# A change to a kernel

A Trainium2 kernel in raw Bass. Each change is traced through the code before it is run; then its result is given, and at the end why.

## The inputs

From the reference program:

~~~python
kernel_name = 'mk_adj_preln_d2_adj_512_702b9b'
_drawn_inputs = setup_inputs
def setup_inputs(seed: int = 0):
    np.random.seed(seed)
    _w = jnp.asarray
    def _rec_inputs():
        import jax
        import jax.numpy as jnp
        _gk = jax.random.key(seed)
        x = -0.0002928 + 1 * jax.random.normal(jax.random.fold_in(_gk, 1), (4096, 512), jnp.float32)
        _w = (1.0 + jnp.arange(4096, dtype=jnp.float32)) ** -0.5
        _w = _w / _w.mean()
        _pij = jnp.clip(0.00195312 * _w[:, None] * _w[None, :], 0.0, 1.0)
        _a = jax.random.uniform(jax.random.fold_in(_gk, 2), (4096, 4096)) < _pij
        _af = _a.astype(jnp.float32)
        adj = _af
        return x, adj
    x, adj = _rec_inputs()
    def _L0_gnn_setup():
        import jax, jax.numpy as jnp
        import numpy as np
        N = 8192
        D_IN = 512
        D_OUT = 512
        NEG_BIG = -9000000000000000.0
        key = jax.random.key(seed)
        kx, ka, kw, kb, kn, ke = jax.random.split(key, 6)
        x = jax.random.normal(kx, (N, D_IN), dtype=jnp.float32)
        adj = (jax.random.uniform(ka, (N, N)) > 0.9).astype(jnp.float32)
        stdv = 1.0 / np.sqrt(D_OUT)
        weight = jax.random.uniform(kw, (D_IN, D_OUT), minval=-stdv, maxval=stdv, dtype=jnp.float32)
        bias = jax.random.uniform(kb, (D_OUT,), minval=-stdv, maxval=stdv, dtype=jnp.float32)
        node_w = jax.random.uniform(kn, (D_IN, 1), minval=-1.0, maxval=1.0, dtype=jnp.float32)
        stdv_e = 1.0 / np.sqrt(D_IN)
        edge_w = jax.random.uniform(ke, (D_IN, D_IN), minval=-stdv_e, maxval=stdv_e, dtype=jnp.float32)
        return {'x': x, 'adj': adj, 'weight': weight, 'bias': bias, 'node_w': node_w, 'edge_w': edge_w}
    _L0_gnn_all = _L0_gnn_setup()
    _L0_gnn_in = {k: v for k, v in _L0_gnn_all.items() if k in ('weight', 'bias', 'node_w', 'edge_w', )}
    del _L0_gnn_all
    def _L1_gnn_setup():
        import jax, jax.numpy as jnp
        import numpy as np
        key = jax.random.key(seed)
        k1, k2, k3 = jax.random.split(key, 3)
        N, D_in, D_out = (8192, 512, 512)
        features = jax.random.normal(k1, (N, D_in), dtype=jnp.float32)
        adj = jax.random.uniform(k2, (N, N), dtype=jnp.float32)
        limit = float(np.sqrt(6.0 / (D_in + D_out)))
        weight = jax.random.uniform(k3, (D_in, D_out), dtype=jnp.float32, minval=-limit, maxval=limit)
        return {'features': features, 'adj': adj, 'weight': weight}
    _L1_gnn_all = _L1_gnn_setup()
    _L1_gnn_in = {k: v for k, v in _L1_gnn_all.items() if k in ('weight', )}
    del _L1_gnn_all
    return {
        "x": x,
        "adj": adj,
        "L0_gnn_weight": _L0_gnn_in["weight"],
        "L0_gnn_bias": _L0_gnn_in["bias"],
        "L0_gnn_node_w": _L0_gnn_in["node_w"],
        "L0_gnn_edge_w": _L0_gnn_in["edge_w"],
        "L1_gnn_weight": _L1_gnn_in["weight"],
    }
def setup_inputs(seed=0):
    import zlib
    import numpy as np
    out = dict(_drawn_inputs(seed))
    spreads = {}
    factors = {'L0_gnn_weight': 29.767, 'L0_gnn_node_w': 28.863, 'L0_gnn_edge_w': 35.327}
    for name, (base, spread) in spreads.items():
        noise = np.random.default_rng([zlib.crc32(name.encode()), seed]).standard_normal(out[name].shape)
        drawn = base * np.exp(spread * noise) if base else spread * noise
        out[name] = jnp.asarray(drawn.astype(out[name].dtype))
    for name, factor in factors.items():
        out[name] = (out[name] * factor).astype(out[name].dtype)
    return out
~~~

## The kernel

This version passes the check below. Parts that the changes do not touch are left out, as marked.

~~~python
import functools
from contextlib import ExitStack
import concourse.bass as bass
from concourse import mybir
import numpy as np
P = 128
N, D = 4096, 512
TILES = N // P
KD = D // P
CW = 512
CHUNKS = N // CW
BPC = CW // P
GT = 4
GROUPS = TILES // GT
EPS = 1e-5
NEG_BIG = -9000000000000000.0
H_SCALE = 64.0
W_SCALE = 64.0
G_SCALE = 8.0
S_SCALE = 16.0
P_SCALE = 256.0
Y_SCALE = 64.0
E_SCALE = G_SCALE * G_SCALE
SUPER = CW // P
SUPERS = TILES // SUPER
RING = 3
HALF = N // 2
QW = 1024
QUARTERS = N // QW
EXP_PARTS = ((0, 1), (1, 2), (2, 4), (4, 8))
SCORE_BANKS = 3
STAGE, RAW, MOVED = 0, 3, 4
SLOTS = [[STAGE, STAGE + 1, STAGE + 2]] * 6 + [[STAGE, STAGE + 1, STAGE + 2, MOVED + 1],
         [STAGE, STAGE + 1, STAGE + 2, MOVED + 1, RAW, MOVED]]
MASKED_EARLY = 4
EARLY = TILES // 2
LATE_HALVES = 2 * (TILES - EARLY)
MIRRORED_TO = 5
def computed(i, c):
    R = i // SUPER
    return sum(CHUNKS - r // SUPER for r in range(i)) + c - R
def computed_at(n):
    i = 0
    while n >= CHUNKS - i // SUPER:
        n -= CHUNKS - i // SUPER
        i += 1
    return i, n + i // SUPER
def mirrored(i):
    return i % SUPER if i // SUPER <= MIRRORED_TO else 0
def first_moved(i):
    R = i // SUPER
    return R if R <= MIRRORED_TO and i % SUPER < SUPER - 1 else R + 1
def moved(i, c):
    return sum(CHUNKS - first_moved(r) for r in range(i)) + c - first_moved(i)
def is_moved(i, c):
    return c >= first_moved(i)
def moved_blocks(i, c):
    return range(i % SUPER + 1 if c == i // SUPER else 0, BPC)
def moved_total():
    return moved(TILES, first_moved(TILES))
def moved_slot(m):
    return m % 2 if MOVED + 1 not in SLOTS[moved_at(m) // SUPER] else 0
def moved_at(m):
    return next(i for i in range(TILES) if moved(i + 1, first_moved(i + 1)) > m)
def moved_before(m):
    return sum(moved_slot(k) == moved_slot(m) for k in range(m))
H1_AFTER = 5
@functools.lru_cache(None)
def stages():
    turns = []
    for i in range(TILES):
        for c in range(CHUNKS):
            turns.append((i, c))
            if c == H1_AFTER and i >= 2:
                turns.append((i - 2, "h1"))
    turns += [(TILES - 2, "h1"), (TILES - 1, "h1")]
    used, holds, found = {}, {}, {}
    for n, turn in enumerate(turns):
        row = turn[0] if turn[1] != "h1" else min(turn[0] + 2, TILES - 1)
        slots = SLOTS[row // SUPER]
        slot = min(slots, key=lambda k: (used.get(k, -1), slots.index(k)))
        found[turn] = (slot, holds.get(slot))
        used[slot], holds[slot] = n, turn
    return found
def place(j):
    return j % SUPER * CHUNKS + j // SUPER
def exp_count(i, c):
    return i * len(EXP_PARTS) + 1 + next(g for g, (a, b) in enumerate(EXP_PARTS) if a <= c < b)
def wait_from(engine, semaphore, value):
    if isinstance(value, int) and value <= 0:
        return
    engine.wait_ge(semaphore, value)
def build_program(nc, x, adj, weight, bias, node_w, edge_w, weight1, out):
    f32, f16, bf16 = mybir.dt.float32, mybir.dt.float16, mybir.dt.bfloat16
    ALU, ACT, AX = mybir.AluOpType, mybir.ActivationFunctionType, mybir.AxisListType
    adj_16_dram = nc.dram_tensor("adj_16_scratch", (TILES, P, 2 * N), bf16, kind="Internal").ap()[:, :, 0:N]
    scores_dram = nc.dram_tensor("scores_scratch", (TILES, P, N), f32, kind="Internal").ap()
    x1_dram = nc.dram_tensor("x1_scratch", (TILES, P, D), f32, kind="Internal").ap()
    x_groups = x.rearrange("(g t p) d -> g p t d", t=GT, p=P)
    x_tiles = x.rearrange("(t p) d -> t p d", p=P)
    adj_tiles = adj.rearrange("(t p) n -> t p n", p=P)
    out_tiles = out.rearrange("(t p) d -> t p d", p=P)
    with ExitStack() as ctx:
        def sb(name, shape, dt):
            return ctx.enter_context(nc.sbuf_tensor(name, shape, dt))
        def sem(name):
            return ctx.enter_context(nc.semaphore(name))
        gT_hi = sb("gT_hi", [P, KD, N], f16)
        gT_lo = sb("gT_lo", [P, KD, N], f16)
        s_hi = sb("s_hi", [P, TILES, D], f16)
        s_lo = sb("s_lo", [P, TILES, D], f16)
        probs = sb("probs", [P, N], f32)
        arena = sb("arena", [P, 5, 4096], bf16)
        w1_hl = sb("w1_hl", [P, 2, KD, D], f16)
        shared = sb("shared", [P, 8192], f16)
        x_sb = sb("x_sb", [P, D], f32)
        scoresT_sb = sb("scoresT_sb", [P, 2, BPC, P], f32)
        h1_sb = sb("h1_sb", [P, D], f32)
        h1T = sb("h1T", [P, 2, KD, P], f16)
        bias_sb = sb("bias_sb", [P, D], f32)
        ident = sb("ident", [P, P], f32)
        ones = sb("ones", [P, P], f32)
        half = sb("half", [P, GT], f32)
        logits = sb("logits", [P, TILES], f32)
        node_att = sb("node_att", [P, TILES], f32)
        node_col = sb("node_col", [P, 1], f32)
        node_neg = sb("node_neg", [P, 1], f32)
        node_sum = sb("node_sum", [P, 1], f32)
# ... lines 129 to 156 left out
        pT = arena[:, 3:5].rearrange("p a n -> p (a n)").bitcast(f16).rearrange(
            "p (c h b n) -> p c h b n", c=CHUNKS, h=2, b=BPC)
        w_hl = arena[:, 4].bitcast(f16).rearrange("p (h k n) -> p h k n", h=2, k=KD)
        hT = [a.rearrange("p (h k n) -> p h k n", h=2, k=KD)
# ... lines 161 to 181 left out
        banks = ctx.enter_context(nc.psum_tensor("banks", [P, 8, 512], f32))
# ... lines 183 to 274 left out
        def _(sp):
# ... lines 276 to 291 left out
            def load_adj(n):
                wait_from(sp, probs_made, (n - RING + 1) * (CHUNKS // 2))
                sp.dma_start(ring[n % RING], adj_tiles[n // 2, :, n % 2 * HALF:(n % 2 + 1) * HALF]).then_inc(ring_in[n % RING], 16)
            def load_x(i):
                sp.dma_start(x_sb[:, :], x_tiles[i]).then_inc(x_in, 16)
# ... lines 297 to 303 left out
            def load_scores(i, c):
                if i % SUPER == 0:
                    for r in range(c * SUPER, (c + 1) * SUPER):
                        m = moved(r, i // SUPER)
                        sp.wait_ge(scoresT_out[moved_slot(m)], (moved_before(m) + 1) * 16)
                sp.wait_ge(pT_lo_made, (i - 1) * CHUNKS + c + 1)
                sp.dma_start(probs[:, c * CW:(c + 1) * CW], scores_dram[i, :, c * CW:(c + 1) * CW]).then_inc(loaded_in[c], 16)
            def load_mirror(i):
                c = i // SUPER
                for r in range(c * SUPER, i):
                    m = moved(r, c)
                    sp.wait_ge(scoresT_out[moved_slot(m)], (moved_before(m) + 1) * 16)
                sp.wait_ge(pT_lo_made, (i - 1) * CHUNKS + c + 1)
                width = mirrored(i) * P
                sp.dma_start(probs[:, c * CW:c * CW + width], scores_dram[i, :, c * CW:c * CW + width]).then_inc(mirror_in, 16)
            def transpose_probs(i, c):
                n = i * CHUNKS + c
                sp.wait_ge(pT_lo_made, n + 1)
                if n == 0:
                    sp.wait_ge(s_done, TILES)
                wait_from(sp, att_done, n - CHUNKS + 1)
                sp.dma_start_transpose(pT[:, c].rearrange("p h b n -> p (h b) n"),
                                       stage[stages()[i, c][0]].rearrange("p h n -> p (h n)")).then_inc(pT_in[c], 16)
            def transpose_h1(i):
                sp.wait_ge(h1_lo_made, i + 1)
                wait_from(sp, y_done, i)
                sp.dma_start_transpose(h1T[:, :, :, :].rearrange("p h k n -> p (h k) n"),
                                       stage[stages()[i, "h1"][0]].rearrange("p h n -> p (h n)")).then_inc(h1T_in, 16)
            def store_x1(i):
                sp.wait_ge(x1_made, i + 1)
                sp.dma_start(x1_dram[i], x_sb[:, :]).then_inc(x1_out, 16)
            def next_x(i):
                sp.wait_ge(x1_out, i * 16)
                sp.wait_ge(h1_made, i)
                load_x(i)
            def store_adj(i, q):
                sp.wait_ge(adj_16_made, i * QUARTERS + q + 1)
                sp.dma_start(adj_16_dram[i, :, q * QW:(q + 1) * QW], adj_16[:, q % 2]).then_inc(adj_16_out[q % 2], 16)
            def store_scoresT(i, c):
                m = moved(i, c)
                sp.wait_ge(scoresT_made, m + 1)
                b = moved_blocks(i, c)[0]
                sp.dma_start(scores_dram[c * BPC + b:(c + 1) * BPC, :, i * P:(i + 1) * P].rearrange("b p n -> p b n"),
                              scoresT_sb[:, moved_slot(m), b:BPC]).then_inc(scoresT_out[moved_slot(m)], 16)
            def step(i):
                if i >= 2:
                    store_x1(i - 2)
                if 0 < i < EARLY:
                    store_adj(i, 3)
                for c in range(first_moved(i) if i != 1 else 3, CHUNKS):
                    store_scoresT(i, c)
                for c in range(CHUNKS):
                    transpose_probs(i, c)
                    if c == H1_AFTER and i >= 2:
                        transpose_h1(i - 2)
                    if i == 0 and c in (3, 4, 5):
                        store_scoresT(1, c - 3)
                    if i + 1 < EARLY and c in (3, 5, 7):
                        store_adj(i + 1, (c - 3) // 2)
                    if i + 1 < TILES and c < (i + 1) // SUPER:
                        load_scores(i + 1, c)
                    if mirrored(i + 1) and c == (i + 1) // SUPER:
                        load_mirror(i + 1)
                    if c == 2 and 2 * i + 3 < 2 * TILES:
                        load_adj(2 * i + 3)
                    if c == 6 and 2 * i + 4 < 2 * TILES:
                        load_adj(2 * i + 4)
                    if c == 4 and i >= 2:
                        next_x(i - 1)
            for q in range(QUARTERS):
                store_adj(0, q)
            for i in range(TILES):
                step(i)
            def load_adjT(G, t, slot, arrived):
                sp.dma_start_transpose(adjT_grp[slot][t].rearrange("p (j n) -> p j n", n=P),
                                       adj_16_dram[G * GT + t]).then_inc(arrived, 16)
            def load_x1(G, slot):
                sp.dma_start(x1_grp[:, slot], x1_dram[G * GT:(G + 1) * GT].rearrange("t p d -> p t d")).then_inc(x1_in[slot], 16)
            store_x1(TILES - 2)
            for sl in range(2):
                sp.wait_ge(adj_16_out[sl], EARLY * 2 * 16)
            sp.wait_ge(probs_made, TILES * CHUNKS)
            load_adjT(0, 0, 0, adjT_in_first[0])
            load_adjT(0, 1, 0, adjT_in_first[1])
            transpose_h1(TILES - 2)
            next_x(TILES - 1)
            load_adjT(0, 2, 0, adjT_in_first[2])
            sp.wait_ge(att_done, TILES * CHUNKS - CHUNKS // 2)
            load_adjT(0, 3, 0, adjT_in_first[3])
            transpose_h1(TILES - 1)
            store_x1(TILES - 1)
            sp.wait_ge(att_done, TILES * CHUNKS)
            for t in range(GT):
                load_adjT(1, t, 1, adjT_in[1])
            sp.wait_ge(x1_out, TILES * 16)
            load_x1(0, 0)
            load_x1(1, 1)
            def load_late(n):
                if n >= 2:
                    sp.wait_ge(odd_made, 2 * EARLY + n - 1)
                    sp.wait_ge(late_16_made, n - 1)
                sp.dma_start(late_adj[n % 2], adj_tiles[EARLY + n // 2, :, n % 2 * HALF:(n % 2 + 1) * HALF]).then_inc(late_in[n % 2], 16)
            def store_late(n):
                sp.wait_ge(late_16_made, n + 1)
                sp.dma_start(adj_16_dram[EARLY + n // 2, :, n % 2 * HALF:(n % 2 + 1) * HALF], late_16[:, n % 2]).then_inc(late_16_out[n % 2], 16)
            def group(G, slot, ahead):
                for t in range(GT):
                    if ahead:
                        sp.wait_ge(z_done, G * GT + t + 1)
                        if (G + 2) * GT >= EARLY:
                            for sl in range(2):
# ... lines 415 to 456 left out
            def rough_of(i):
                pool.wait_ge(var_made, i + 1 + GROUPS)
                nc.gpsimd.tensor_tensor(rough[:, 0:1], var_eps[:, 0:1], half[:, 0:1], ALU.pow).then_inc(rough_made, 1)
            def add_bias(i):
                pool.wait_ge(x_in, i * 16 + 16)
                nc.gpsimd.tensor_tensor(x_sb[:, :], x_sb[:, :], bias_sb[:, :], ALU.add).then_inc(xb_made, 1)
# ... lines 463 to 468 left out
        def _(act):
            def hi_of_weight(to, src, arrived):
                act.wait_ge(arrived, 16)
                nc.scalar.activation(to, src, ACT.Copy, scale=W_SCALE).then_inc(w_hi_made, 1)
            hi_of_weight(edge_hl[:, 0].rearrange("p k n -> p (k n)"), stage_edge, edge_in)
            def hT_hi(g, k, slot):
                act.wait_ge(hT_done, g * KD + k + 1)
                if slot == 2 and k == 0:
                    act.wait_ge(logits_made, (GROUPS - 1) * GT)
                wait_from(act, s_done, (g - 1) * GT)
                nc.scalar.activation(hT[slot][:, 0, k], hT_ps[k % 2], ACT.Relu).then_inc(hT_hi_made, 1)
            def s_hi_of(j, t):
                act.wait_ge(s_done, j + 1)
                nc.scalar.activation(s_hi[:, bass.ds(j, 1)].rearrange("p o d -> p (o d)"), s_ps[t % 2],
                                     ACT.Copy, scale=S_SCALE / (H_SCALE * W_SCALE)).then_inc(s_hi_made, 1)
            def project(g, ahead, supports=True):
                first = isinstance(g, int) and g == 0
                for m in range(KD):
                    if ahead is not None and not first:
                        hT_hi(g + 1, m, ahead)
                    act.wait_ge(g_done, g * KD + m + 1)
                    nc.scalar.activation(gT_hi[:, m, bass.ds(g * CW, CW)], g_ps[m % 2], ACT.Copy,
                                         scale=G_SCALE / (H_SCALE * W_SCALE)).then_inc(g_hi_made, 1)
                for t in range(GT if supports else 0):
                    if first:
                        hT_hi(1, t, 1)
                    s_hi_of(g * GT + t, t)
# ... lines 496 to 506 left out
            def cast_adj(i, q):
                n = 2 * i + q // 2
                act.wait_ge(ring_in[n % RING], (n // RING + 1) * 16)
                wait_from(act, penalty_made, i * QUARTERS + q - 1)
                wait_from(act, adj_16_out[q % 2], min(2 * i + q // 2, 2 * EARLY) * 16)
                nc.scalar.activation(adj_16[:, q % 2], ring[n % RING][:, q % 2 * QW:(q % 2 + 1) * QW], ACT.Copy).then_inc(adj_16_made, 1)
            def exp_part(i, g):
                a, b = EXP_PARTS[g]
                piece = probs[:, a * CW:b * CW]
                act.wait_ge(max_step, i * 2 + 2)
                nc.scalar.activation(piece, piece, ACT.Exp, bias=neg_max[:, :], scale=1.0 / E_SCALE,
                                     accum_out=chunk_sum[:, i % 2, g:g + 1]).then_inc(exp_made, 1)
            def raw_of(i, c):
                act.wait_ge(masked, i * CHUNKS + c + 1)
                m = moved(i, c)
                wait_from(act, scoresT_done, m)
                a = moved_blocks(i, c)[0] * P
                nc.scalar.activation(raw[:, a:CW], score_ps[computed(i, c) % SCORE_BANKS][:, a:CW],
                                     ACT.Copy).then_inc(raw_made, 1)
            def copy_scoresT(i, c):
                m = moved(i, c)
                act.wait_ge(scoresT_done, m + 1)
                wait_from(act, scoresT_out[moved_slot(m)], moved_before(m) * 16)
                b = moved_blocks(i, c)[0]
                nc.scalar.activation(scoresT_sb[:, moved_slot(m), b:BPC].rearrange("p b n -> p (b n)"),
                                     scoresT_ps[m % 2][:, b * P:CW], ACT.Copy).then_inc(scoresT_made, 1)
            def stage_free(i, c):
                slot, before = stages()[i, c]
                row = i if c != "h1" else i + 2
                if before is None:
                    if slot == RAW:
                        act.wait_ge(scoresT_done, moved_total())
                    if slot in (MOVED, MOVED + 1):
                        act.wait_ge(scoresT_out[slot - MOVED],
                                    16 * sum(moved_slot(m) == slot - MOVED for m in range(moved(row, first_moved(row)))))
                elif before[1] == "h1":
                    act.wait_ge(h1T_in, (before[0] + 1) * 16)
                else:
                    act.wait_ge(pT_in[before[1]], (before[0] + 1) * 16)
                return slot
            def p_hi_of(i, c):
                n = i * CHUNKS + c
                act.wait_ge(probs_made, n + 1)
                slot = stage_free(i, c)
                nc.scalar.activation(stage[slot][:, 0], probs[:, c * CW:(c + 1) * CW], ACT.Copy,
                                     scale=P_SCALE).then_inc(pT_hi_made, 1)
            def h1_hi_of(i):
                act.wait_ge(h1_made, i + 1)
                slot = stage_free(i, "h1")
                nc.scalar.activation(stage[slot][:, 0], h1_sb[:, :], ACT.Relu).then_inc(h1_hi_made, 1)
            def y_hi_of(i):
                act.wait_ge(y_done, i + 1)
                act.wait_ge(score_done, computed(i // SUPER * SUPER + SUPER - 1, CHUNKS - 1) + 1)
                nc.scalar.activation(y_hi[:, place(i)], y_ps, ACT.Copy,
                                     scale=Y_SCALE / (H_SCALE * W_SCALE)).then_inc(y_hi_made, 1)
            def step(i):
                R = i // SUPER
                for c in range(first_moved(i) if i != 1 else BPC, CHUNKS):
                    raw_of(i, c)
                    if c > first_moved(i):
                        copy_scoresT(i, c - 1)
                    if i == 0 and c % 2:
                        s_hi_of((GROUPS - 1) * GT + c // 2, c // 2)
                    if i == 0 and c == 4:
                        act.wait_ge(node_step, 4)
                        nc.scalar.activation(node_att[:, :], logits[:, :], ACT.Exp, bias=node_neg[:, :], scale=1.0 / H_SCALE,
                                             accum_out=node_sum[:, :]).then_inc(node_exp_made, 1)
                exp_part(i, 0)
                exp_part(i, 1)
                if R < CHUNKS - 1:
                    copy_scoresT(i, CHUNKS - 1)
                exp_part(i, 2)
                if i == 0:
                    cast_adj(1, 0)
                p_hi_of(i, 0)
                exp_part(i, 3)
                if i == 0:
                    cast_adj(1, 1)
                p_hi_of(i, 1)
                if 0 < i < TILES - 1:
                    cast_adj(i + 1, 0)
                if i == 0:
                    raw_of(1, 0)
                p_hi_of(i, 2)
                if i == 0:
                    raw_of(1, 1)
                    copy_scoresT(1, 0)
                p_hi_of(i, 3)
                if i == 0:
                    raw_of(1, 2)
                    copy_scoresT(1, 1)
                if 0 < i < TILES - 1:
                    cast_adj(i + 1, 1)
                p_hi_of(i, 4)
                if i == 0:
                    raw_of(1, 3)
                    copy_scoresT(1, 2)
                if i >= 3:
                    y_hi_of(i - 3)
                p_hi_of(i, 5)
                if i >= 2:
                    h1_hi_of(i - 2)
                p_hi_of(i, 6)
                if i + 1 < TILES:
                    cast_adj(i + 1, 2)
                p_hi_of(i, 7)
                if i + 1 < TILES:
                    cast_adj(i + 1, 3)
            act.wait_ge(g_done, GROUPS * KD)
            for q in range(QUARTERS):
                cast_adj(0, q)
            for i in range(TILES):
                step(i)
            y_hi_of(TILES - 3)
            h1_hi_of(TILES - 2)
            y_hi_of(TILES - 2)
            h1_hi_of(TILES - 1)
            y_hi_of(TILES - 1)
            def cast_late(n):
                act.wait_ge(late_in[n % 2], (n // 2 + 1) * 16)
                wait_from(act, late_16_out[n % 2], n // 2 * 16)
                nc.scalar.activation(late_16[:, n % 2], late_adj[n % 2], ACT.Copy).then_inc(late_16_made, 1)
            for G in range(GROUPS):
                if G >= 2:
                    act.wait_ge(out_stored[G % 2], G // 2 * GT * 16)
                for t in range(GT):
                    act.wait_ge(z_done, G * GT + t + 1)
                    nc.scalar.activation(out_grp[:, G % 2, t], banks[:, G % 2 * GT + t, :], ACT.Relu,
                                         scale=1.0 / Y_SCALE).then_inc(relu_made, 1)
                    for n in range(2 * (G * GT + t), 2 * (G * GT + t) + 2):
                        if n < LATE_HALVES:
                            cast_late(n)
            act.wait_ge(odd_count_made, 1)
            with act.If(act.value_load(odd_count[0:1, 0:1]) > 0):
                with act.Fori(0, TILES) as i:
                    for c in range(CHUNKS):
                        if c == 0:
                            act.wait_ge(exact_z_done, i)
                        act.wait_ge(exact_adjT_done, i * CHUNKS + c + 1)
                        nc.scalar.activation(exact_adjT[:, c * CW:(c + 1) * CW], banks[:, c % 2, :],
                                             ACT.Copy).then_inc(exact_adjT_made, 1)
                    act.wait_ge(exact_z_done, i + 1)
                    act.wait_ge(exact_stored, i * 16)
                    nc.scalar.activation(exact_out, banks[:, 2, :], ACT.Relu, scale=1.0 / Y_SCALE).then_inc(exact_relu_made, 1)
            with act.Else():
                act.wait_ge(odd_count_made, 1)
        @block.vector
        def _(dve):
            def lo_of(to, src, scale, hi, made):
                nc.vector.scalar_tensor_tensor(out=to, in0=src, scalar=scale, in1=hi,
                                               op0=ALU.mult, op1=ALU.subtract).then_inc(made, 1)
            def newton_step(n, width):
                nc.vector.tensor_tensor(newton[:, 0:width], rough[:, 0:width], rough[:, 0:width], ALU.mult).then_inc(stats_made, 1)
                dve.wait_ge(stats_made, n + 1)
                nc.vector.tensor_tensor(newton[:, 0:width], newton[:, 0:width], var_eps[:, 0:width], ALU.mult).then_inc(stats_made, 1)
                dve.wait_ge(stats_made, n + 2)
                nc.vector.tensor_scalar(newton[:, 0:width], newton[:, 0:width], -0.5 * H_SCALE, 1.5 * H_SCALE,
                                        ALU.mult, ALU.add).then_inc(stats_made, 1)
                dve.wait_ge(stats_made, n + 3)
                nc.vector.tensor_tensor(rstd[:, 0:width], newton[:, 0:width], rough[:, 0:width], ALU.mult).then_inc(stats_made, 1)
                dve.wait_ge(stats_made, n + 4)
            GROUP_STATS = GT + 1 + 4
            def gather_stats(g, slot):
                for t in range(GT):
                    nc.vector.bn_stats(stats[:, t, :], xg[:, slot, t]).then_inc(stats_made, 1)
            def gather_variances(g):
                for t in range(GT):
                    last = nc.vector.bn_aggr(moments[:, t, :], stats[:, t, :])
                last.then_inc(stats_made, 1)
                dve.wait_ge(stats_made, g * GROUP_STATS + GT + 1)
                nc.vector.tensor_scalar(var_eps[:, :], moments[:, :, 1], EPS, None, ALU.add).then_inc(var_made, 1)
            def normalise(g, slot):
                dve.wait_ge(rough_made, g + 1)
                newton_step(g * GROUP_STATS + GT + 1, GT)
                for t in range(GT):
                    nc.vector.tensor_scalar(hg[slot][:, t], xg[:, slot, t], moments[:, t, 0:1], rstd[:, t:t + 1],
                                            ALU.subtract, ALU.mult).then_inc(h_made, 1)
            def add_logits(g, slot, t):
                wait_from(dve, logits_made, g * GT + t)
                nc.vector.scalar_tensor_tensor(out=node_products, in0=hg[slot][:, t], scalar=0.0, in1=node_w_sb[:, :],
                                               op0=ALU.max, op1=ALU.mult,
                                               accum_out=logits[:, bass.ds(g * GT + t, 1)]).then_inc(logits_made, 1)
            def hT_lo(g, k, slot):
                dve.wait_ge(hT_hi_made, g * KD + k + 1)
                nc.vector.scalar_tensor_tensor(out=hT[slot][:, 1, k], in0=hT_ps[k % 2], scalar=0.0, in1=hT[slot][:, 0, k],
                                               op0=ALU.max, op1=ALU.subtract).then_inc(hT_lo_made, 1)
            def s_lo_of(j, t):
                dve.wait_ge(s_hi_made, j + 1)
                tile = bass.ds(j, 1)
                lo_of(s_lo[:, tile].rearrange("p o d -> p (o d)"), s_ps[t % 2], S_SCALE / (H_SCALE * W_SCALE),
                      s_hi[:, tile].rearrange("p o d -> p (o d)"), s_lo_made)
            def project(g, slot, ahead, x_count, supports=True):
# ... lines 699 to 719 left out
                if x_count is not None:
                    dve.wait_ge(xg_in[slot], x_count)
                    dve.wait_ge(hT_done, g * KD + KD)
                    gather_stats(g + 2, slot)
                for t in range(GT if supports else 0):
                    if first:
                        hT_lo(1, t, 1)
# ... lines 727 to 764 left out
            nc.vector.tensor_scalar(node_row[:, :], ones[:, :], node_col[:, :], None, ALU.mult).then_inc(node_step, 1)
            def make_penalty(i, q):
                n = i * QUARTERS + q
                dve.wait_ge(adj_16_made, n + 1)
                wait_from(dve, masked, (n - 1) * 2)
                wait_from(dve, mirror_masked, sum(mirrored(r) > 0 and r * QUARTERS + r // SUPER // 2 <= n - 2 for r in range(i + 1)))
                nc.vector.tensor_scalar(penalty[:, q % 2], adj_16[:, q % 2], 0.0,
                                        NEG_BIG * E_SCALE, ALU.is_le, ALU.mult).then_inc(penalty_made, 1)
            def find_odd(i, h):
                n = 2 * i + h
                dve.wait_ge(ring_in[n % RING], (n // RING + 1) * 16)
                nc.vector.tensor_reduce(out=odd_half[:, n:n + 1], in_=ring[n % RING].bitcast(mybir.dt.uint16)[:, 0:2 * HALF:2],
                                        axis=AX.X, op=ALU.max).then_inc(odd_made, 1)
            def mask_mirror(i):
                c = i // SUPER
                width = mirrored(i) * P
                n = sum(mirrored(r) > 0 for r in range(i))
                piece = probs[:, c * CW:c * CW + width]
                dve.wait_ge(mirror_in, (n + 1) * 16)
                dve.wait_ge(penalty_made, i * QUARTERS + c // 2 + 1)
                nc.vector.tensor_tensor_reduce(piece, piece, penalty[:, c // 2 % 2, c % 2 * CW:c % 2 * CW + width],
                                               1.0, -3.0e38, ALU.add, ALU.max, chunk_max[:, CHUNKS:CHUNKS + 1]).then_inc(mirror_masked, 1)
            def mask_scores(i, c):
                piece = probs[:, c * CW:(c + 1) * CW]
                R = i // SUPER
                if c < R:
                    dve.wait_ge(loaded_in[c], (i - (c + 1) * SUPER + 1) * 16)
                else:
                    dve.wait_ge(score_done, computed(i, c) + 1)
                dve.wait_ge(penalty_made, i * QUARTERS + c // 2 + 1)
                a = mirrored(i) * P if c == R else 0
                nc.vector.tensor_tensor_reduce(piece[:, a:CW],
                                               piece if c < R else score_ps[computed(i, c) % SCORE_BANKS][:, a:CW],
                                               penalty[:, c // 2 % 2, c % 2 * CW + a:(c % 2 + 1) * CW],
                                               1.0, -3.0e38, ALU.add, ALU.max, chunk_max[:, c:c + 1]).then_inc(masked, 1)
            def times_adj(i, c):
                n = 2 * i + c // 4
                dve.wait_ge(exp_made, exp_count(i, c))
                piece = probs[:, c * CW:(c + 1) * CW]
                nc.vector.tensor_tensor(piece, piece, ring[n % RING][:, c % 4 * CW:(c % 4 + 1) * CW], ALU.mult).then_inc(probs_made, 1)
            def p_lo_of(i, c):
                n = i * CHUNKS + c
                dve.wait_ge(pT_hi_made, n + 1)
                to = stage[stages()[i, c][0]]
                lo_of(to[:, 1], probs[:, c * CW:(c + 1) * CW], P_SCALE, to[:, 0], pT_lo_made)
            STATS0 = GROUPS * GROUP_STATS
            TILE_STATS = 2 + 4
            def gather_stats1(i):
                dve.wait_ge(x1_made, i + 1)
                nc.vector.bn_stats(stats[:, 0, :], x_sb[:, :]).then_inc(stats_made, 1)
            def gather_variance1(i):
                base = STATS0 + i * TILE_STATS
                dve.wait_ge(stats_made, base + 1)
                nc.vector.bn_aggr(moments[:, 0, :], stats[:, 0, :]).then_inc(stats_made, 1)
                dve.wait_ge(stats_made, base + 2)
                nc.vector.tensor_scalar(var_eps[:, 0:1], moments[:, 0, 1:2], EPS, None, ALU.add).then_inc(var_made, 1)
            def normalise1(i):
                dve.wait_ge(rough_made, i + 1 + GROUPS)
                newton_step(STATS0 + i * TILE_STATS + 2, 1)
                wait_from(dve, h1_lo_made, i)
                nc.vector.tensor_scalar(h1_sb[:, :], x_sb[:, :], moments[:, 0, 0:1], rstd[:, 0:1],
                                        ALU.subtract, ALU.mult).then_inc(h1_made, 1)
            def h1_lo_of(i):
                dve.wait_ge(h1_hi_made, i + 1)
                to = stage[stages()[i, "h1"][0]]
                nc.vector.scalar_tensor_tensor(out=to[:, 1], in0=h1_sb[:, :], scalar=0.0, in1=to[:, 0],
                                               op0=ALU.max, op1=ALU.subtract).then_inc(h1_lo_made, 1)
            def y_lo_of(i):
                dve.wait_ge(y_hi_made, i + 1)
                lo_of(y_lo[:, place(i)], y_ps, Y_SCALE / (H_SCALE * W_SCALE), y_hi[:, place(i)], y_lo_made)
            def make_row_fac(i):
                if i == 0:
                    dve.wait_ge(node_step, 6)
                dve.wait_ge(exp_made, (i + 1) * len(EXP_PARTS))
                nc.vector.reduce_sum(out=row_sum[:, :], in_=chunk_sum[:, i % 2, :], axis=AX.X).then_inc(sum_step, 1)
                dve.wait_ge(sum_step, i * 3 + 1)
                nc.vector.reciprocal(row_rec[:, :], row_sum[:, :]).then_inc(sum_step, 1)
                dve.wait_ge(sum_step, i * 3 + 2)
                nc.vector.tensor_tensor(row_fac[:, i % 2:i % 2 + 1], row_rec[:, :], node_att[:, i:i + 1], ALU.mult).then_inc(sum_step, 1)
            def make_x1(i):
                dve.wait_ge(sum_step, i * 3 + 3)
                dve.wait_ge(xb_made, i + 1)
                dve.wait_ge(att_done, (i + 1) * CHUNKS)
                nc.vector.scalar_tensor_tensor(out=x_sb[:, :], in0=att_ps[i % 2], scalar=row_fac[:, i % 2:i % 2 + 1], in1=x_sb[:, :],
                                               op0=ALU.mult, op1=ALU.add).then_inc(x1_made, 1)
            def step(i):
                R = i // SUPER
                if i >= 2:
                    make_x1(i - 2)
                for c in range(min(R, MASKED_EARLY) if i != 1 else BPC, CHUNKS):
                    if c in (4, 6):
                        make_penalty(i, c // 2)
                    mask_scores(i, c)
                    if c == R and mirrored(i):
                        mask_mirror(i)
                    if i == 0 and c % 2:
                        s_lo_of((GROUPS - 1) * GT + c // 2, c // 2)
                    if i == 0 and c == 2:
                        dve.wait_ge(node_row_done, 1)
                        nc.vector.tensor_reduce(out=node_neg[:, :], in_=y_ps[:, 0:P], axis=AX.X, op=ALU.max,
                                                negate=True).then_inc(node_step, 1)
                        dve.wait_ge(node_step, 3)
                        nc.vector.tensor_scalar(node_neg[:, :], node_neg[:, :], 1.0 / H_SCALE, None, ALU.mult).then_inc(node_step, 1)
                    if i == 0 and c == 6:
                        dve.wait_ge(node_total_done, 1)
                        nc.vector.reciprocal(node_rec[:, :], y_ps[:, 0:1]).then_inc(node_step, 1)
                        dve.wait_ge(node_step, 5)
                        nc.vector.tensor_scalar(node_att[:, :], node_att[:, :], node_rec[:, :], 1.0 / (P_SCALE * S_SCALE),
                                                ALU.mult, ALU.mult).then_inc(node_step, 1)
                dve.wait_ge(masked, i * CHUNKS + CHUNKS)
                wait_from(dve, mirror_masked, sum(mirrored(r) > 0 for r in range(i + 1)))
                nc.vector.tensor_reduce(out=row_max[:, :], in_=chunk_max[:, 0:CHUNKS + (mirrored(i) > 0)], axis=AX.X, op=ALU.max).then_inc(max_step, 1)
                dve.wait_ge(max_step, i * 2 + 1)
                nc.vector.tensor_scalar(neg_max[:, :], row_max[:, :], -1.0 / E_SCALE, None, ALU.mult).then_inc(max_step, 1)
                if i < EARLY:
                    find_odd(i, 1)
                times_adj(i, 0)
                for c in range(CHUNKS):
                    if c + 1 < CHUNKS:
                        times_adj(i, c + 1)
                    if i >= 2:
                        if c == 0:
                            gather_stats1(i - 2)
                        if c == 1:
                            gather_variance1(i - 2)
                        if c == 2:
                            normalise1(i - 2)
                        if c == 5 and i >= 3:
                            y_lo_of(i - 3)
                    if i + 1 < TILES:
                        if i and c in (3, 4):
                            make_penalty(i + 1, c - 3)
                        if c == 6 and i + 1 < EARLY:
                            find_odd(i + 1, 0)
                        if 3 <= c < 3 + min((i + 1) // SUPER, MASKED_EARLY):
                            mask_scores(i + 1, c - 3)
                    if c == 5:
                        make_row_fac(i)
                    p_lo_of(i, c)
                    if c == H1_AFTER and i >= 2:
                        h1_lo_of(i - 2)
                    if i == 0 and c < BPC:
                        if c % 2 == 0:
                            make_penalty(1, c // 2)
                        dve.wait_ge(pT_lo_made, c + 1)
                        mask_scores(1, c)
                    if i == 0 and c == BPC:
                        mask_mirror(1)
            make_penalty(0, 0)
            make_penalty(0, 1)
            find_odd(0, 0)
            for i in range(TILES):
                step(i)
            make_x1(TILES - 2)
            y_lo_of(TILES - 3)
            gather_stats1(TILES - 2)
            gather_variance1(TILES - 2)
            normalise1(TILES - 2)
            h1_lo_of(TILES - 2)
            make_x1(TILES - 1)
            gather_stats1(TILES - 1)
            gather_variance1(TILES - 1)
            normalise1(TILES - 1)
            h1_lo_of(TILES - 1)
            y_lo_of(TILES - 2)
            y_lo_of(TILES - 1)
            def search_late(n):
                k = 2 * EARLY + n
                dve.wait_ge(late_in[n % 2], (n // 2 + 1) * 16)
                nc.vector.tensor_reduce(out=odd_half[:, k:k + 1], in_=late_adj[n % 2].bitcast(mybir.dt.uint16)[:, 0:2 * HALF:2],
                                        axis=AX.X, op=ALU.max).then_inc(odd_made, 1)
            for G in range(GROUPS):
                dve.wait_ge(x1_in[G % 2], (G // 2 + 1) * 16)
                for t in range(GT):
                    T = G * GT + t
                    dve.wait_ge(relu_made, T + 1)
                    nc.vector.tensor_tensor(out_grp[:, G % 2, t], out_grp[:, G % 2, t], x1_grp[:, G % 2, t],
                                            ALU.add).then_inc(out_made, 1)
                    if 2 * T < LATE_HALVES:
                        search_late(2 * T)
# ... lines 945 to 965 left out
        def _(pe):
            def product(bank, stationary, moving, done):
                for k in range(KD):
                    for n, (a, b) in enumerate(((0, 0), (0, 1), (1, 0))):
                        last = nc.tensor.matmul(bank, stationary(a, k), moving(b, k), start=(k == 0 and n == 0),
                                                stop=(k == KD - 1 and n == 2))
                last.then_inc(done, 1)
            def transposed(bank, block_of, done, blocks=range(BPC)):
                for b in blocks:
                    last = nc.tensor.transpose(bank[:, b * P:(b + 1) * P], block_of(b), ident[:, :])
                last.then_inc(done, 1)
            def transpose_h(g, k, slot):
                pe.wait_ge(h_made, g * GT + GT)
                wait_from(pe, hT_lo_made, g * KD + k - 1)
                transposed(hT_ps[k % 2], lambda t: hg[slot][:, t, k * P:(k + 1) * P], hT_done)
            def support(j, slot, t):
                wait_from(pe, s_lo_made, j - 1)
                rows = slice(t * P, (t + 1) * P)
                product(s_ps[t % 2], lambda a, k: hT[slot][:, a, k, rows], lambda b, k: w_hl[:, b, k, :], s_done)
            def project(g, slot, ahead, supports=True):
# ... lines 986 to 994 left out
                if first:
                    pe.wait_ge(w_lo_made, 2)
                for t in range(GT if supports else 0):
                    if first:
                        transpose_h(1, t, 1)
# ... lines 1000 to 1008 left out
            project(GROUPS - 3, 1, 0)
            project(GROUPS - 2, 0, 1)
            project(GROUPS - 1, 2, None, supports=False)
            def make_scores(i, c):
                n = computed(i, c)
                if n >= SCORE_BANKS:
                    r, k = computed_at(n - SCORE_BANKS)
                    pe.wait_ge(masked, r * CHUNKS + k + 1)
                    if is_moved(r, k):
                        pe.wait_ge(raw_made, moved(r, k) + 1)
                a = mirrored(i) * P if c == i // SUPER else 0
                product(score_ps[n % SCORE_BANKS][:, a:CW], lambda h, k: (gT_hi, gT_lo)[h][:, k, i * P:(i + 1) * P],
                        lambda h, k: (gT_hi, gT_lo)[h][:, k, c * CW + a:(c + 1) * CW], score_done)
            def transpose_scores(i, c):
                m = moved(i, c)
                pe.wait_ge(raw_made, m + 1)
                wait_from(pe, scoresT_made, m - 1)
                transposed(scoresT_ps[m % 2], lambda b: raw[:, b * P:(b + 1) * P], scoresT_done,
                           moved_blocks(i, c))
            def make_y(i):
                pe.wait_ge(h1T_in, (i + 1) * 16)
                wait_from(pe, y_lo_made, i)
                product(y_ps, lambda a, k: h1T[:, a, k, :], lambda b, k: w1_hl[:, b, k, :], y_done)
            def add_products(i, c):
                pe.wait_ge(pT_in[c], (i + 1) * 16)
                if c == 0:
                    wait_from(pe, x1_made, i - 1)
                    if i == 0:
                        pe.wait_ge(s_lo_made, TILES)
                for b in range(BPC):
                    j = c * BPC + b
                    for m, (h, s) in enumerate(((0, s_hi), (0, s_lo), (1, s_hi))):
                        last = nc.tensor.matmul(att_ps[i % 2], pT[:, c, h, b, :], s[:, j, :], start=(j == 0 and m == 0),
                                                stop=(j == TILES - 1 and m == 2))
                last.then_inc(att_done, 1)
            def step(i):
                R = i // SUPER
                for c in range(R, CHUNKS):
                    if i == 0 and c == CHUNKS - 1:
                        pe.wait_ge(g_lo_made, GROUPS * KD)
                    make_scores(i, c)
                    if c > first_moved(i):
                        transpose_scores(i, c - 1)
                    if i == 0 and c % 2:
                        support((GROUPS - 1) * GT + c // 2, 2, c // 2)
                    if i == 0 and c == 0:
                        pe.wait_ge(node_step, 2)
                        nc.tensor.matmul(y_ps[:, 0:P], node_row[:, :], ident[:, :], start=True, stop=True).then_inc(node_row_done, 1)
                    if i == 0 and c == 5:
                        pe.wait_ge(node_exp_made, 1)
                        nc.tensor.matmul(y_ps[:, 0:1], ones[:, :], node_sum[:, :], start=True, stop=True).then_inc(node_total_done, 1)
                if i == 0:
                    transpose_scores(i, CHUNKS - 1)
                for c in range(CHUNKS if i else 0):
                    add_products(i - 1, c)
                    if c == 0 and R < CHUNKS - 1:
                        transpose_scores(i, CHUNKS - 1)
                    if c == 1 and i >= 3:
                        make_y(i - 3)
            pe.wait_ge(g_lo_made, (GROUPS - 1) * KD + 2)
            for i in range(TILES):
                step(i)
            for c in range(CHUNKS):
                add_products(TILES - 1, c)
                if c == 1:
                    make_y(TILES - 3)
                if c == 7:
                    make_y(TILES - 2)
            def add_rows(slot, t, blocks):
                for j in blocks:
                    for m, y in enumerate((y_hi, y_lo)):
                        last = nc.tensor.matmul(banks[:, slot * GT + t, :], adjT_grp[slot][t][:, j * P:(j + 1) * P],
                                                y[:, place(j), :], start=(j == 0 and m == 0), stop=(j == TILES - 1 and m == 1))
                if blocks[-1] == TILES - 1:
                    last.then_inc(z_done, 1)
            pe.wait_ge(y_lo_made, TILES - 2)
            pe.wait_ge(adjT_in_first[0], 16)
            add_rows(0, 0, range(TILES - 2))
            pe.wait_ge(adjT_in_first[1], 16)
            add_rows(0, 1, range(CHUNKS))
            make_y(TILES - 1)
            add_rows(0, 1, range(CHUNKS, TILES - 2))
            pe.wait_ge(y_lo_made, TILES)
            for t in range(2):
                add_rows(0, t, range(TILES - 2, TILES))
            for t in range(2, GT):
                pe.wait_ge(adjT_in_first[t], 16)
                add_rows(0, t, range(TILES))
            pe.wait_ge(adjT_in[1], GT * 16)
            for t in range(GT):
                add_rows(1, t, range(TILES))
            with pe.Fori(1, GROUPS // 2) as s:
                for slot in range(2):
                    pe.wait_ge(adjT_in[slot], s * (GT * 16) + slot * (GT * 16))
                    pe.wait_ge(relu_made, (s * 2 + slot - 1) * GT)
                    for t in range(GT):
                        add_rows(slot, t, range(TILES))
# ... lines 1106 to 1129 left out
_INS = ["x", "adj", "L0_gnn_weight", "L0_gnn_bias", "L0_gnn_node_w", "L0_gnn_edge_w", "L1_gnn_weight"]
def kernel(**inputs):
# ... lines 1132 to 1135 left out
    for name in _INS:
        a = np.ascontiguousarray(inputs[name])
        arrays[f"in_{name}"] = a
        args.append(nc.dram_tensor(f"in_{name}", a.shape, mybir.dt.from_np(a.dtype), kind="ExternalInput").ap())
    out = nc.dram_tensor("out", (N, D), mybir.dt.float32, kind="ExternalOutput").ap()
    build_program(nc, *args, out)
    results = run_bass_kernel_spmd(nc, [arrays], core_ids=[0])
    return results.results[0]["out"]
~~~

## The check

Each version is built for the chip and then run in the instruction-level simulator with its race detector on. The run must end, and the outputs must be finite and agree with the reference within bounds. A version can fail by a data race, a semaphore race, a deadlock, NaN or inf, wrong values, a read of memory that it has not written, or a refusal by the build. The simulator fills memory that was never written with NaN and refuses most reads of bytes that still belong to an earlier tile. The race detector takes semaphore waits and drains, with what follows from them, as order. Queue order serves between TensorE's matmuls and transposes, except in the row-tile case below; on another engine it does not order a compute instruction's write after an earlier compute instruction's read, whatever the distance. It also counts as data races, when nothing orders them, two engines on one PSUM bank and 32-partition quadrant, reads included; two matmuls from different row tiles of one tiling mode into one bank and quadrant; and two Pool instructions in which different Q7 cores both read or both write the same 16 partitions, the cores being counted from each operand's start partition. A wait on an engine's compute instruction covers its earlier compute instructions. Most reads of SBUF or PSUM bytes last written under another tensor's name are refused, padding included.

## Change 1, to the kernel above

~~~diff
--- before.py
+++ after.py
@@ -84,6 +84,8 @@
     return found
 def place(j):
     return j % SUPER * CHUNKS + j // SUPER
+def masked_early(i):
+    return BPC if i in (1, 2) else min(i // SUPER, MASKED_EARLY)
 def exp_count(i, c):
     return i * len(EXP_PARTS) + 1 + next(g for g, (a, b) in enumerate(EXP_PARTS) if a <= c < b)
 def wait_from(engine, semaphore, value):
@@ -350,7 +352,7 @@
                     store_x1(i - 2)
                 if 0 < i < EARLY:
                     store_adj(i, 3)
-                for c in range(first_moved(i) if i != 1 else 3, CHUNKS):
+                for c in range(3 if i in (1, 2) else first_moved(i), CHUNKS):
                     store_scoresT(i, c)
                 for c in range(CHUNKS):
                     transpose_probs(i, c)
@@ -370,6 +372,9 @@
                         load_adj(2 * i + 4)
                     if c == 4 and i >= 2:
                         next_x(i - 1)
+                if i == 1:
+                    for c in range(first_moved(2), 3):
+                        store_scoresT(2, c)
             for q in range(QUARTERS):
                 store_adj(0, q)
             for i in range(TILES):
@@ -561,7 +566,7 @@
                                      scale=Y_SCALE / (H_SCALE * W_SCALE)).then_inc(y_hi_made, 1)
             def step(i):
                 R = i // SUPER
-                for c in range(first_moved(i) if i != 1 else BPC, CHUNKS):
+                for c in range((first_moved(i), BPC + 1, BPC)[i if i < 3 else 0], CHUNKS):
                     raw_of(i, c)
                     if c > first_moved(i):
                         copy_scoresT(i, c - 1)
@@ -603,13 +608,27 @@
                     copy_scoresT(1, 2)
                 if i >= 3:
                     y_hi_of(i - 3)
+                if i == 1:
+                    raw_of(2, 0)
                 p_hi_of(i, 5)
+                if i == 1:
+                    raw_of(2, 1)
+                    copy_scoresT(2, 0)
                 if i >= 2:
                     h1_hi_of(i - 2)
                 p_hi_of(i, 6)
+                if i == 1:
+                    raw_of(2, 2)
+                    copy_scoresT(2, 1)
                 if i + 1 < TILES:
                     cast_adj(i + 1, 2)
                 p_hi_of(i, 7)
+                if i == 0:
+                    raw_of(1, BPC)
+                    copy_scoresT(1, BPC - 1)
+                if i == 1:
+                    raw_of(2, 3)
+                    copy_scoresT(2, 2)
                 if i + 1 < TILES:
                     cast_adj(i + 1, 3)
             act.wait_ge(g_done, GROUPS * KD)
@@ -851,8 +870,8 @@
                 R = i // SUPER
                 if i >= 2:
                     make_x1(i - 2)
-                for c in range(min(R, MASKED_EARLY) if i != 1 else BPC, CHUNKS):
-                    if c in (4, 6):
+                for c in range(masked_early(i) + (i == 1), CHUNKS):
+                    if c == 4 and i != 1 or c == 6:
                         make_penalty(i, c // 2)
                     mask_scores(i, c)
                     if c == R and mirrored(i):
@@ -896,10 +915,13 @@
                             make_penalty(i + 1, c - 3)
                         if c == 6 and i + 1 < EARLY:
                             find_odd(i + 1, 0)
-                        if 3 <= c < 3 + min((i + 1) // SUPER, MASKED_EARLY):
+                        if i and 3 <= c < 3 + masked_early(i + 1):
                             mask_scores(i + 1, c - 3)
                     if c == 5:
                         make_row_fac(i)
+                    if i == 0 and c == CHUNKS - 1:
+                        make_penalty(1, 2)
+                        mask_scores(1, BPC)
                     p_lo_of(i, c)
                     if c == H1_AFTER and i >= 2:
                         h1_lo_of(i - 2)
@@ -1047,6 +1069,9 @@
                     if i == 0 and c == CHUNKS - 1:
                         pe.wait_ge(g_lo_made, GROUPS * KD)
                     make_scores(i, c)
+                    if i == 1 and c == BPC + 1:
+                        for k in range(BPC):
+                            add_products(0, k)
                     if c > first_moved(i):
                         transpose_scores(i, c - 1)
                     if i == 0 and c % 2:
@@ -1060,8 +1085,9 @@
                 if i == 0:
                     transpose_scores(i, CHUNKS - 1)
                 for c in range(CHUNKS if i else 0):
-                    add_products(i - 1, c)
-                    if c == 0 and R < CHUNKS - 1:
+                    if i != 1 or c >= BPC:
+                        add_products(i - 1, c)
+                    if c == (BPC if i == 1 else 0) and R < CHUNKS - 1:
                         transpose_scores(i, CHUNKS - 1)
                     if c == 1 and i >= 3:
                         make_y(i - 3)
~~~

### Trace

1. Hunks in order.
   - New `masked_early(i)`: BPC = 4 for rows 1 and 2, else `min(i // SUPER, 4)`.
   - SP `step`: stores of `scoresT_sb` for row 2 start at c = 3. `store_scoresT(2, 0..2)` goes to the end of step 1.
   - ACT `step`: row 1 starts at `raw_of(1,5)` and row 2 at `raw_of(2,4)`. `raw_of(1,4)` and `copy_scoresT(1,3)` end step 0. `raw_of(2,0..3)` and `copy_scoresT(2,0..2)` go into step 1. Semaphores: `masked`, `raw_made`, `scoresT_done`, `scoresT_made`, `scoresT_out`.
   - DVE `step`: the first loop starts at `masked_early(i) + (i == 1)`, and the `make_penalty` condition changes. Early masking of row i+1 uses `masked_early(i + 1)`. `make_penalty(1,2)` and `mask_scores(1,4)` run at step 0, c = 7. Buffers: `probs`, `penalty`, `chunk_max`.
   - PE `step`: `add_products(0, 0..3)` goes between `make_scores(1,5)` and `transpose_scores(1,4)`. The later loop skips those four and moves the last transpose of row 1 to c = 4.

2. SP order against copy order. m for row 1 is 8..15, and for row 2 it is 16..23, since `first_moved` is 0 for rows 0 to 2. Stores run (1,0..2) in step 0, (1,3..7) at the head of step 1, (2,0..2) at its end, and (2,3..) at the head of step 2. Could the late (2,0) store block ACT? `copy_scoresT(2,2)`, m = 18, slot 0, needs m = 16 stored. SP reaches that store after `transpose_probs(1,7)`, which needs `pT_lo_made` 16, hence `pT_hi_made` 16. ACT issues `p_hi_of(1,7)` before `copy_scoresT(2,2)`, so no cycle forms. `copy_scoresT(2,0)` and `(2,1)` need m = 14 and 15, stored at the head of step 1.

3. ACT at the end of step 0. `raw_of(1,4)` waits `masked` 13, and DVE issues `mask_scores(1,4)` before `p_lo_of(0,7)`. The mask waits `score_done` 13: n = 12, whose make waits (1,1), `masked` 10, already done at c = 1, and `raw_made` 10, issued earlier. `copy_scoresT(1,3)` needs `transpose_scores(1,3)`, which PE issues at c = 4, ahead of the inserted products. It also needs m = 9 stored, which SP does at c = 4 of step 0. These waits can all be met.

4. DVE at step 0, c = 7. `make_penalty(1,2)`, n = 6, waits `adj_16_made` 7. `cast_adj(1,2)` comes before `p_hi_of(0,7)` on ACT; it needs `penalty_made` 5 and `store_adj(1,0)`, done at SP c = 3. It also waits `masked` 10 and `mirror_masked`: row 1 gives 4 + 0 <= 4, so the count is 1. `mask_mirror(1)` ran at c = 4 (`if i == 0 and c == BPC`), so it is met.

5. Does `mask_scores(1,4)` overwrite `probs` chunk 4 without order after `p_lo_of(0,4)` read it? The mask waits `penalty_made` 7, incremented by the DVE instruction issued after `p_lo_of(0,6)`. A wait on an engine's compute instruction covers its earlier compute instructions, so the write is ordered. ACT's read of that chunk is covered by `pT_hi_made` in `p_lo_of`.

6. PE in step 1. `make_scores(1,5)`, n = 13, waits (1,2): `masked` 11 and `raw_made` 11, both from step 0. Then `add_products(0,0..3)` waits `pT_in[0..3]` at 16, from SP's step 0 transposes; `s_lo_made` TILES comes from DVE's step 0. `raw_of(1,5)` on ACT needs `transpose_scores(1,4)`, which follows these products, and nothing they wait for lies behind it. The products stay in order 0..7, so `start` and `stop` in `att_ps[0]` fall on the right matmuls. Closed.

7. DVE in step 1. The first loop runs c = 5, 6, 7; c = 6 issues `make_penalty(1,3)`. The order of `masked` stays row-major: 13 before, 14..16 here. In the second loop `make_penalty(2,0)` and `(2,1)` come at c = 3 and 4, and `mask_scores(2,0..3)` at c = 3..6. Overwrites of `probs`: chunks 0 and 1 wait `penalty_made` 9, which covers `p_lo_of(1,0..2)`. Chunks 2 and 3 wait 10, which covers through `p_lo_of(1,3)`. Ordered.

8. ACT's step 1 insertions. `raw_of(2,0)` follows `p_hi_of(1,4)` and waits `masked` 17, issued at DVE c = 3, before `p_lo_of(1,3)`. The score's make is n = 16, after (1,5) is masked and copied, and after `add_products(0,4..7)`, which need only step 0 transposes. `raw_of(2,1)`, `(2,2)` and `(2,3)` match DVE c = 4, 5, 6, and each `p_lo_of` there needs only a `p_hi_of` already issued. No circular wait.

9. Who masks the mirrored part of row 2? `mirrored(2)` = 2, so `mask_scores(2,0)` starts at a = 256 and `probs[:, 0:256]` is left to `mask_mirror(2)`. The calls of `mask_mirror` are `if c == R and mirrored(i):` in the first loop and `mask_mirror(1)` in step 0. Before the change row 2 entered the first loop at `min(0, 4)` = 0, so c = 0 = R called it. Now the range is `range(masked_early(2) + 0, 8)` = 4..7, and R = 0 is never met. The new early line holds only `mask_scores(i + 1, c - 3)`. So `mask_mirror(2)` is never issued.

10. Who waits for it? `mirror_masked` is incremented only in `mask_mirror`, and it stands at 1 on entering step 2. `make_penalty(2,1)`, n = 9, still asks for 1, as row 2 gives 8 <= 7, false. In step 2, c = 4, `make_penalty(2,2)` has n = 10: row 1 gives 4 <= 8 and row 2 gives 8 <= 8, so it waits for `mirror_masked` >= 2. The only engine that could raise it is DVE, blocked on this very wait. Past it, the wait before `row_max`, `sum(mirrored(r) > 0 for r in range(3))` = 2, is stuck too.

11. Could an omitted line issue it? DVE's `step` is printed in full, and the omitted DVE parts lie in the partly left out `project`, the setup before `make_penalty`, and the tail after row 31. For rows 4 and up `masked_early` is at most R, so c = R is still met there and only row 2 is broken. Row 3 has masked_early 0 and calls its own mirror.

12. Before DVE's step 2 no unordered access turned up, and the earlier waits close. The DVE wait for `mirror_masked` 2 is certain on every schedule. With DVE stopped, ACT, PE and SP run dry behind `masked`, `pT_lo_made` and `scoresT_out`. The missing mirror mask would also spoil values, but the run cannot get that far. The forecast is a hang in row 2.

Verdict before the run: it deadlocks (chance of passing: 3 in 100).

### Result

The version deadlocked.

~~~text
DeadlockException: Deadlock detected!
simulate(): machine quiescent with 18 timeline(s) still parked — deadlock:
  core 0 I-11263: parked on SemWait { wait: SyncWait { sync_type: semaphore, id: 135, ant_name: Some("raw_made"), wait_mode: sem_ge_imm, wait_value: Some(21), wait_reg: None }, receive_overhead_ns: 12 }
  core 0 I-222: parked on SemWait { wait: SyncWait { sync_type: semaphore, id: 137, ant_name: Some("scoresT_made"), wait_mode: sem_ge_imm, wait_value: Some(20), wait_reg: None }, receive_overhead_ns: 0 }
  core 0 I-2417: parked on SemWait { wait: SyncWait { sync_type: semaphore, id: 112, ant_name: Some("var_made"), wait_mode: sem_ge_imm, wait_value: Some(9), wait_reg: None }, receive_overhead_ns: 35 }
[cut]
~~~

## Trying a fix

Steps 9 and 10 hold. The message is cut before any `mirror_masked` wait, but `raw_made` 21 is `transpose_scores(2,4)`, `scoresT_made` 20 is `store_scoresT(2,3)`, and `var_made` 9 is `rough_of(0)`: all behind DVE's stop in step 2. `mask_mirror(2)` must run before `make_penalty(2,2)`.

~~~diff
--- before.py
+++ after.py
@@ -923,4 +923,6 @@
                         make_penalty(1, 2)
                         mask_scores(1, BPC)
+                    if i == 1 and c == CHUNKS - 1:
+                        mask_mirror(2)
                     p_lo_of(i, c)
                     if c == H1_AFTER and i >= 2:
~~~

At c = 7 of step 1 the mirror mask needs `mirror_in` 32, which SP raises after `transpose_probs(1,0)`, and `penalty_made` 9. Neither lies behind this point. Penalty slot 0 still holds row 2's first quarter, and the wait orders the overwrite of `chunk_max` column 8 after row 1's reduction. `mirror_masked` then reaches 2. The remaining risk is a later race among the moved raws and copies that the hang hid, though their counts close. Chance of passing: 90 in 100.

The patched version passed the check.

The run confirms that raising `mirror_masked` to 2 in step 1 ends the hang, and no later race showed; the patched version was not run on a chip. It cures the fault: the lost mask of row 2's mirrored columns is issued again. It keeps the whole change and gives up no part of it. The mask could also stand right after `mask_scores(2,0)` at c = 3, since its waits hold there too.

## Why change 1 failed

The rule comes from the code: a wait for a count needs enough increments that do not themselves depend on the wait: one issued by the waiting engine must stand ahead of the wait, and one from elsewhere must not be held up by anything behind it. Before the change row 2 entered DVE's first loop at c = 0, so `if c == R and mirrored(i):` issued its mirror mask ahead of the later penalties. By the code's semaphores a chip would hang too (not run).

The trace in hindsight. Steps 9 and 10 decided it, and both hold.

Step 12 is right that ACT stops behind `masked`, by the code at `raw_of(2,4)`, but false for PE and SP in "run dry behind `masked`, `pT_lo_made` and `scoresT_out`". PE is parked on `raw_made` and SP, by its printed order, on `scoresT_made`, ahead of its next `pT_lo_made` wait.

The passing run bears out that ACT's inserted copies do not block, as steps 2 and 8 held. The second fault named, the missing mirror mask for row 2, went with the first, as the patched version issues that mask. Step 11 noted the left-out `project` and tail.

To carry over. When a change moves a loop's start past an index at which a conditional call sits, check that the call is still issued for each row that skips the index, and evaluate the waits that count its increments for those rows.
